# Adapter-MLP kernel with conditioned mixing: ordering of the GpSimd constant set-up in a hand-synchronised kernel

A Trainium2 kernel in raw Bass, reviewed for correctness before it was run.

## The reference

~~~python
import numpy as np
import jax
import jax.numpy as jnp
def _softmax(x, axis=-1):
    return jax.nn.softmax(x, axis=axis)
def _gelu(x):
    return jax.nn.gelu(x, approximate=True)
def _silu(x):
    return jax.nn.silu(x)
def _sigmoid(x):
    return jax.nn.sigmoid(x)
def _layernorm(x, axis=-1, eps=1e-05):
    m = jnp.mean(x, axis=axis, keepdims=True)
    v = jnp.var(x, axis=axis, keepdims=True)
    return (x - m) / jnp.sqrt(v + eps)
def _scatter_add(tgt, idx, src, axis=0):
    return tgt.at[idx].add(src)
def _segment_sum(src, seg, n):
    return jax.ops.segment_sum(src, seg, n)
kernel_name = 'mk_cond_resid_d2_seqx_r8_fa2a04'
def setup_inputs(seed: int=0):
    np.random.seed(seed)
    _w = jnp.asarray
    def _rec_inputs():
        import jax
        import jax.numpy as jnp
        _rk = jax.random.key(seed)
        x = -7.109e-05 + 0.9999 * jax.random.normal(jax.random.fold_in(_rk, 1), (64, 32, 256), jnp.float32)
        _lenS = 32 - jax.random.randint(jax.random.fold_in(_rk, 7), (64,), 0, max(1, 32 // 4) + 1, jnp.int32)
        _lenS2 = 32 - jax.random.randint(jax.random.fold_in(_rk, 8), (64,), 0, max(1, 32 // 4) + 1, jnp.int32)
        itok_B_1_198 = jax.random.randint(jax.random.fold_in(_rk, 11), (64,), 1, 199, jnp.int32)
        itok_B_0_7 = jax.random.randint(jax.random.fold_in(_rk, 12), (64,), 0, 8, jnp.int32)
        return (x, itok_B_1_198, itok_B_0_7)
    x, itok_B_1_198, itok_B_0_7 = _rec_inputs()
    def _L0_cond_setup():
        import jax, jax.numpy as jnp
        import numpy as np
        B, C, T = (128, 32, 256)
        S, D = (200, 32)
        key = jax.random.key(seed)
        k1, k2, k3 = jax.random.split(key, 3)
        x = jax.random.normal(k1, (B, C, T), dtype=jnp.float32)
        conditions = jax.random.randint(k2, (B,), 0, S, dtype=jnp.int64)
        weights = jax.random.normal(k3, (S, C, D), dtype=jnp.float32) / jnp.sqrt(jnp.float32(C))
        return {'x': x, 'conditions': conditions, 'weights': weights}
    _L0_cond_all = _L0_cond_setup()
    _L0_cond_in = {k: v for k, v in _L0_cond_all.items() if k in ('weights',)}
    del _L0_cond_all
    def _L1_cond_setup():
        import jax, jax.numpy as jnp
        import numpy as np
        def _lora_linear(x, W, A, B, adapter_indices):
            base = jnp.einsum('bsd,df->bsf', x, W)
            Ai = A[adapter_indices]
            Bi = B[adapter_indices]
            lora = jnp.einsum('bsr,brf->bsf', jnp.einsum('bsd,bdr->bsr', x, Ai), Bi)
            return base + lora
        key = jax.random.key(seed)
        ks = jax.random.split(key, 10)
        H, I, N, R = (256, 1024, 8, 16)
        B, S = (4, 256)
        std_h = 1.0 / np.sqrt(H)
        std_i = 1.0 / np.sqrt(I)
        x = jax.random.normal(ks[0], (B, S, H), dtype=jnp.float32)
        adapter_indices = jax.random.randint(ks[1], (B,), 0, N, dtype=jnp.int32)
        Wg = jax.random.normal(ks[2], (H, I), dtype=jnp.float32) * std_h
        Wu = jax.random.normal(ks[3], (H, I), dtype=jnp.float32) * std_h
        Wd = jax.random.normal(ks[4], (I, H), dtype=jnp.float32) * std_i
        Ag = jax.random.normal(ks[5], (N, H, R), dtype=jnp.float32) * std_h
        Bg = jnp.zeros((N, R, I), dtype=jnp.float32) + 0.01
        Au = jax.random.normal(ks[6], (N, H, R), dtype=jnp.float32) * std_h
        Bu = jnp.zeros((N, R, I), dtype=jnp.float32) + 0.01
        Ad = jax.random.normal(ks[7], (N, I, R), dtype=jnp.float32) * std_i
        Bd = jnp.zeros((N, R, H), dtype=jnp.float32) + 0.01
        return {'x': x, 'Wg': Wg, 'Wu': Wu, 'Wd': Wd, 'Ag': Ag, 'Bg': Bg, 'Au': Au, 'Bu': Bu, 'Ad': Ad, 'Bd': Bd, 'adapter_indices': adapter_indices}
    _L1_cond_all = _L1_cond_setup()
    _L1_cond_in = {k: v for k, v in _L1_cond_all.items() if k in ('Wg', 'Wu', 'Wd', 'Ag', 'Bg', 'Au', 'Bu', 'Ad', 'Bd')}
    del _L1_cond_all
    return {'x': x, 'itok_B_1_198': itok_B_1_198, 'itok_B_0_7': itok_B_0_7, 'L0_cond_weights': _L0_cond_in['weights'], 'L1_cond_Wg': _L1_cond_in['Wg'], 'L1_cond_Wu': _L1_cond_in['Wu'], 'L1_cond_Wd': _L1_cond_in['Wd'], 'L1_cond_Ag': _L1_cond_in['Ag'], 'L1_cond_Bg': _L1_cond_in['Bg'], 'L1_cond_Au': _L1_cond_in['Au'], 'L1_cond_Bu': _L1_cond_in['Bu'], 'L1_cond_Ad': _L1_cond_in['Ad'], 'L1_cond_Bd': _L1_cond_in['Bd']}
def reference(x, itok_B_1_198, itok_B_0_7, L0_cond_weights, L1_cond_Wg, L1_cond_Wu, L1_cond_Wd, L1_cond_Ag, L1_cond_Bg, L1_cond_Au, L1_cond_Bu, L1_cond_Ad, L1_cond_Bd):
    import jax
    import jax.numpy as jnp
    def _L0_cond_ref(x, conditions, weights):
        import jax, jax.numpy as jnp
        import numpy as np
        B, C, T = (128, 32, 256)
        S, D = (200, 32)
        w = weights[conditions]
        return jnp.einsum('bct,bcd->bdt', x, w)
    def _L1_cond_ref(x, Wg, Wu, Wd, Ag, Bg, Au, Bu, Ad, Bd, adapter_indices):
        import jax, jax.numpy as jnp
        import numpy as np
        def _lora_linear(x, W, A, B, adapter_indices):
            base = jnp.einsum('bsd,df->bsf', x, W)
            Ai = A[adapter_indices]
            Bi = B[adapter_indices]
            lora = jnp.einsum('bsr,brf->bsf', jnp.einsum('bsd,bdr->bsr', x, Ai), Bi)
            return base + lora
        gate = _lora_linear(x, Wg, Ag, Bg, adapter_indices)
        up = _lora_linear(x, Wu, Au, Bu, adapter_indices)
        h = jax.nn.silu(gate) * up
        return _lora_linear(h, Wd, Ad, Bd, adapter_indices)
    x = x + _L0_cond_ref(x, itok_B_1_198, L0_cond_weights)
    x = x + _L1_cond_ref(x, L1_cond_Wg, L1_cond_Wu, L1_cond_Wd, L1_cond_Ag, L1_cond_Bg, L1_cond_Au, L1_cond_Bu, L1_cond_Ad, L1_cond_Bd, itok_B_0_7)
    return x
_drawn_inputs = setup_inputs
def setup_inputs(seed=0):
    import zlib
    import numpy as np
    out = dict(_drawn_inputs(seed))
    spreads = {'L1_cond_Bg': (0.009999999776482582, 0.2),
     'L1_cond_Bu': (0.009999999776482582, 0.2),
     'L1_cond_Bd': (0.009999999776482582, 0.2)}
    factors = {}
    for name, (base, spread) in spreads.items():
        noise = np.random.default_rng([zlib.crc32(name.encode()), seed]).standard_normal(out[name].shape)
        drawn = base * np.exp(spread * noise) if base else spread * noise
        out[name] = jnp.asarray(drawn.astype(out[name].dtype))
    for name, factor in factors.items():
        out[name] = (out[name] * factor).astype(out[name].dtype)
    return out
~~~

## The kernel before

This version failed with a data race:

~~~text
RaceCondition: Serialization hazard (Pool instruction with Q7 core 0 writing SBUF partitions 96-111 then Pool instruction with Q7 core 6 writing SBUF partitions 96-111): the earlier instruction is Pool instruction #10 and engine Pool is only synchronized with Pool instructions through #9 when the current instruction issues; two Q7 cores both reading, or both writing, the same 16 SBUF partitions at the same time can corrupt data and hang the Pool engine (seen on trn2 hardware). Make the Pool engine wait for the earlier instruction's completion before it issues the current one.
Earlier instruction:
I-123 :  PL Iota wait:S[index_const_ready]>=4 out=[dt.float32@c_index_set+96:[[1, 32], [1, 1]]] pattern=[[0, 1]] base=0 channel_multiplier=1  update:S[index_const_ready]++1
Current instruction:
I-124 :  PL Memset out=[dt.float32@ident_set:[[128, 128], [1, 128]]] mode=Const constant=0  update:S[ident_memset]++1
~~~

~~~python
from contextlib import ExitStack
import concourse.bass as bass
from concourse import mybir
from concourse.alu_op_type import AluOpType as ALU
F32 = mybir.dt.float32
F32R = mybir.dt.float32r
I32 = mybir.dt.int32
U32 = mybir.dt.uint32
ACT = mybir.ActivationFunctionType
HI, LO = 0, 1
PASSES = ((HI, HI), (HI, LO), (LO, HI))
def cond_lora_block(
    nc: bass.Bass,
    x: bass.AP,
    condition: bass.AP,
    adapter: bass.AP,
    w_cond: bass.AP,
    Wg: bass.AP,
    Wu: bass.AP,
    Wd: bass.AP,
    Ag: bass.AP,
    Bg: bass.AP,
    Au: bass.AP,
    Bu: bass.AP,
    Ad: bass.AP,
    Bd: bass.AP,
    out: bass.AP,
):
    B, C, H = x.shape
    S = w_cond.shape[0]
    I = Wg.shape[1]
    N, _, R = Ag.shape
    P = 128
    TB = P // C
    TILES = B * C // P
    GT = 4
    T = GT * P
    GROUPS = TILES // GT
    GB = GT * TB
    HK = H // P
    Q = I // P
    WCH = 4
    WC = I // WCH
    QC = Q // WCH
    NR = N * R
    assert NR == P and T == 512 and TB * C == P and H == 256
    AC = 2 * HK + Q
    A_ROWS = N * AC
    RB = R // 4
    tiles_of = lambda ap: ap.rearrange("b c t -> (b c) t").rearrange("(j p) t -> p j t", p=P)
    x_dram = tiles_of(x)
    out_dram = tiles_of(out)
    w_rows = w_cond.rearrange("s c d -> (s c) d")
    with ExitStack() as ctx:
        def sb(name, shape, dt):
            return ctx.enter_context(nc.sbuf_tensor(name, shape, dt))
        def sem(name):
            return ctx.enter_context(nc.semaphore(name))
        ident = sb("ident", [P, P], F32)
        ident_r = sb("ident_r", [P, P], F32R)
        eye_c = sb("eye_c", [P, C], F32)
        p_index = sb("p_index", [P, 1], F32)
        c_index = sb("c_index", [P, 1], F32)
        cond_bc = sb("cond_bc", [P, B], I32)
        adapter_bc = sb("adapter_bc", [P, B], I32)
        w_row_index = sb("w_row_index", [P, TILES], U32)
        mask_d = sb("mask_d", [P, B], F32)
        mask_ge = sb("mask_ge", [P, B], F32)
        mask = sb("mask", [P, B], F32)
        x_raw = sb("x_raw", [P, GT, H], F32)
        xs = [sb(f"x_{s}", [P, GT, H], F32R) for s in ("hi", "lo")]
        w_gathered = sb("w_gathered", [P, TILES, C], F32)
        w_plus_i = sb("w_plus_i", [P, GT, C], F32)
        mix = [sb(f"mix_{s}", [P, GT, P], F32R) for s in ("hi", "lo")]
        x1 = [sb(f"x1_{s}", [P, HK, T], F32R) for s in ("hi", "lo")]
        w_raw = [sb(f"w_raw_{m}", [P, HK, I], F32) for m in ("g", "u")]
        w_gu = [[sb(f"w_{m}_{s}", [P, HK, I], F32R) for s in ("hi", "lo")] for m in ("g", "u")]
        wd = [sb(f"wd_{s}", [P, Q, H], F32R) for s in ("hi", "lo")]
        a_rows = sb("a_rows", [A_ROWS, P, R], F32)
        a_t = [sb(f"a_t_{s}", [P, AC, N, R], F32R) for s in ("hi", "lo")]
        b_raw = sb("b_raw", [P, 2 * I + H], F32)
        b_all = [sb(f"b_{s}", [P, 2 * I + H], F32R) for s in ("hi", "lo")]
        z32 = sb("z32", [P, T], F32)
        z = [[sb(f"z_{m}_{s}", [P, T], F32R) for s in ("hi", "lo")] for m in ("g", "u")]
        zd = [sb(f"zd_{s}", [P, T], F32R) for s in ("hi", "lo")]
        h32 = sb("h32", [P, 2, T], F32)
        h = [sb(f"h_{s}", [P, Q, T], F32R) for s in ("hi", "lo")]
        out_sb = sb("out_sb", [P, GT, H], F32)
        bank = [ctx.enter_context(nc.psum_tensor(f"bank{i}", [P, 512], F32)) for i in range(8)]
        ps_gate, ps_up, ps_out, ps_misc = bank[0:2], bank[2:4], bank[4:6], bank[6:8]
        wd_raw = w_raw[0][:, :, :].rearrange("p k n -> p (k n)").rearrange("p (q n) -> p q n", q=Q)
        cond_in = sem("cond_in")
        adapter_in = sem("adapter_in")
        x_in = sem("x_in")
        a_in = sem("a_in")
        w_in = [sem(f"w_in{c}") for c in range(WCH)]
        b_in = sem("b_in")
        wd_in = sem("wd_in")
        gathered = [sem(f"gathered{g}") for g in range(GROUPS)]
        consts_ready = sem("consts_ready")
        index_const_ready = sem("index_const_ready")
        ident_memset = sem("ident_memset")
        index_ready = sem("index_ready")
        eye_ready = sem("eye_ready")
        mix_zeroed = sem("mix_zeroed")
        mask_step = sem("mask_step")
        mask_ready = sem("mask_ready")
        ident_r_ready = sem("ident_r_ready")
        x_hi_ready = sem("x_hi_ready")
        x_lo_ready = sem("x_lo_ready")
        w_plus_i_ready = sem("w_plus_i_ready")
        mix_hi_ready = sem("mix_hi_ready")
        mix_ready = sem("mix_ready")
        a_turned = sem("a_turned")
        a_hi_ready = sem("a_hi_ready")
        a_ready = sem("a_ready")
        w_hi_ready = sem("w_hi_ready")
        w_ready = sem("w_ready")
        b_hi_ready = sem("b_hi_ready")
        b_ready = sem("b_ready")
        wd_hi_ready = sem("wd_hi_ready")
        wd_ready = sem("wd_ready")
        mixed = sem("mixed")
        x1_hi_ready = sem("x1_hi_ready")
        x1_ready = sem("x1_ready")
        z_done = sem("z_done")
        z_masked = sem("z_masked")
        z_hi_ready = sem("z_hi_ready")
        z_ready = sem("z_ready")
        gate_up_done = sem("gate_up_done")
        silu_done = sem("silu_done")
        h_done = sem("h_done")
        h_hi_ready = sem("h_hi_ready")
        h_ready = sem("h_ready")
        residual_done = sem("residual_done")
        zd_done = sem("zd_done")
        zd_masked = sem("zd_masked")
        zd_hi_ready = sem("zd_hi_ready")
        zd_ready = sem("zd_ready")
        out_done = sem("out_done")
        out_copied = sem("out_copied")
        out_stored = [sem(f"out_stored{b}") for b in range(2)]
        block = ctx.enter_context(nc.Block())
        def group_mask(g):
            return mask[:, bass.ds(g * GB, GB)].unsqueeze(2).to_broadcast([P, GB, C])
        def by_batch(ap):
            return ap.rearrange("p (b c) -> p b c", c=C)
        def a_source(b, first, n_chunks):
            v = bank[b][:, :].rearrange("p (r e) -> p r e", r=4)
            return v[:, :, first:first + N * n_chunks].rearrange("p r (n c) -> p n c r", n=N)
        def a_place(s, b, first, n_chunks):
            v = a_t[s][:, first:first + n_chunks, :, 4 * b:4 * b + 4]
            return v.rearrange("p c n r -> p n c r")
        A_PARTS = [(0, 0, HK), (N * HK, HK, HK), (2 * N * HK, 2 * HK, Q)]
        @block.sync
        def _(sp):
            sp.dma_start(cond_bc[:, :], condition.partition_broadcast(P)).then_inc(cond_in, 16)
            sp.dma_start(x_raw[:, :, :], x_dram[:, 0:GT, :]).then_inc(x_in, 16)
            for (row, _, k), A in zip(A_PARTS, (Ag, Au, Ad)):
                sp.dma_start(a_rows[row:row + N * k, :, :],
                             A.rearrange("n t r -> (n t) r").rearrange("(e p) r -> e p r", p=P)
                             ).then_inc(a_in, 16)
            for c in range(WCH):
                for m, W in enumerate((Wg, Wu)):
                    sp.dma_start(w_raw[m][:, :, c * WC:(c + 1) * WC],
                                 W.rearrange("(k p) n -> p k n", p=P)[:, :, c * WC:(c + 1) * WC]
                                 ).then_inc(w_in[c], 16)
            sp.wait_ge(w_ready, 2 * WCH)
            sp.dma_start(wd_raw, Wd.rearrange("(q p) n -> p q n", p=P)).then_inc(wd_in, 16)
            def store(g):
                for b in range(2):
                    sp.wait_ge(out_copied, 2 * g + b + 1)
                    sp.dma_start(out_dram[:, bass.ds(g * GT + 2 * b, 2), :],
                                 out_sb[:, 2 * b:2 * b + 2, :]).then_inc(out_stored[b], 16)
            with sp.Fori(0, GROUPS - 1) as g:
                sp.wait_ge(x_hi_ready, g + 1)
                sp.wait_ge(x_lo_ready, g + 1)
                sp.dma_start(x_raw[:, :, :], x_dram[:, bass.ds(g * GT + GT, GT), :]).then_inc(x_in, 16)
                store(g)
            store(GROUPS - 1)
            for b in range(2):
                sp.wait_ge(out_stored[b], 16 * GROUPS)
        @block.gpsimd
        def _(pool):
            nc.gpsimd.iota(p_index[:, :], [[0, 1]], base=0, channel_multiplier=1,
                           allow_small_or_imprecise_dtypes=True).then_inc(index_const_ready, 1)
            for q in range(TB):
                pool.wait_ge(index_const_ready, q + 1)
                nc.gpsimd.iota(c_index[q * C:(q + 1) * C, :], [[0, 1]], base=0, channel_multiplier=1,
                               allow_small_or_imprecise_dtypes=True).then_inc(index_const_ready, 1)
            nc.gpsimd.memset(ident[:, :], 0.0).then_inc(ident_memset, 1)
            pool.wait_ge(ident_memset, 1)
            nc.gpsimd.affine_select(out=ident[:, :], in_=ident[:, :], compare_op=ALU.not_equal, fill=1.0,
                                    base=0, pattern=[[-1, P]], channel_multiplier=1
                                    ).then_inc(consts_ready, 1)
            pool.wait_ge(index_ready, TB)
            for j in range(TILES):
                nc.gpsimd.indirect_dma_start(
                    w_gathered[:, j, :], None, w_rows,
                    bass.IndirectOffsetOnAxis(ap=w_row_index[:, j:j + 1], axis=0),
                ).then_inc(gathered[j // GT], 16)
                if j == GT - 1:
                    pool.wait_ge(x_hi_ready, 1)
                    nc.gpsimd.tensor_tensor(xs[LO][:, :, :], x_raw[:, :, :], xs[HI][:, :, :].bitcast(F32),
                                            ALU.subtract).then_inc(x_lo_ready, 1)
            def z_lo(g):
                for m in range(2):
                    pool.wait_ge(z_hi_ready, 2 * g + m + 1)
                    nc.gpsimd.tensor_tensor(z[m][LO][:, :], z32[:, :], z[m][HI][:, :].bitcast(F32),
                                            ALU.subtract).then_inc(z_ready, 1)
            for m in range(2):
                pool.wait_ge(b_hi_ready, m + 1)
                nc.gpsimd.tensor_tensor(b_all[LO][:, m * I:(m + 1) * I], b_raw[:, m * I:(m + 1) * I],
                                        b_all[HI][:, m * I:(m + 1) * I].bitcast(F32),
                                        ALU.subtract).then_inc(b_ready, 1)
            z_lo(0)
            pool.wait_ge(b_hi_ready, 3)
            nc.gpsimd.tensor_tensor(b_all[LO][:, 2 * I:], b_raw[:, 2 * I:],
                                    b_all[HI][:, 2 * I:].bitcast(F32), ALU.subtract).then_inc(b_ready, 1)
            def group(g, more):
                for i in range(Q):
                    pool.wait_ge(h_hi_ready, Q * g + i + 1)
                    nc.gpsimd.tensor_tensor(h[LO][:, i, :], h32[:, i % 2, :], h[HI][:, i, :].bitcast(F32),
                                            ALU.subtract).then_inc(h_ready, 1)
                    if more and i == 4:
                        pool.wait_ge(x_hi_ready, g + 2)
                        nc.gpsimd.tensor_tensor(xs[LO][:, :, :], x_raw[:, :, :],
                                                xs[HI][:, :, :].bitcast(F32),
                                                ALU.subtract).then_inc(x_lo_ready, 1)
                pool.wait_ge(zd_hi_ready, g + 1)
                nc.gpsimd.tensor_tensor(zd[LO][:, :], z32[:, :], zd[HI][:, :].bitcast(F32),
                                        ALU.subtract).then_inc(zd_ready, 1)
                if more:
                    z_lo(g + 1)
            with pool.Fori(0, GROUPS - 1) as g:
                group(g, True)
            group(GROUPS - 1, False)
        @block.scalar
        def _(act):
            act.dma_start(adapter_bc[:, :], adapter.partition_broadcast(P)).then_inc(adapter_in, 16)
            for m, Bm in enumerate((Bg, Bu, Bd)):
                act.dma_start(b_raw[:, m * I:m * I + Bm.shape[2]],
                              Bm.rearrange("n r i -> (n r) i")).then_inc(b_in, 16)
            def x_hi(g):
                act.wait_ge(x_in, 16 * g + 16)
                nc.scalar.copy(xs[HI][:, :, :], x_raw[:, :, :]).then_inc(x_hi_ready, 1)
            def x1_hi(g):
                for k in range(HK):
                    act.wait_ge(mixed, HK * g + k + 1)
                    nc.scalar.copy(x1[HI][:, k, :], ps_misc[k][:, :]).then_inc(x1_hi_ready, 1)
            def z_hi(g):
                for m in range(2):
                    act.wait_ge(z_masked, 2 * g + m + 1)
                    nc.scalar.copy(z[m][HI][:, :], z32[:, :]).then_inc(z_hi_ready, 1)
            def w_hi(c):
                act.wait_ge(w_in[c], 32)
                for m in range(2):
                    nc.scalar.copy(w_gu[m][HI][:, :, c * WC:(c + 1) * WC],
                                   w_raw[m][:, :, c * WC:(c + 1) * WC]).then_inc(w_hi_ready, 1)
            x_hi(0)
            for b in range(RB):
                act.wait_ge(a_turned, b + 1)
                for row, chunk, k in A_PARTS:
                    nc.scalar.copy(a_place(HI, b, chunk, k), a_source(b, row, k)).then_inc(a_hi_ready, 1)
            x1_hi(0)
            w_hi(0)
            act.wait_ge(b_in, 48)
            for m in range(2):
                nc.scalar.copy(b_all[HI][:, m * I:(m + 1) * I],
                               b_raw[:, m * I:(m + 1) * I]).then_inc(b_hi_ready, 1)
            z_hi(0)
            for c in range(1, WCH):
                w_hi(c)
            nc.scalar.copy(b_all[HI][:, 2 * I:], b_raw[:, 2 * I:]).then_inc(b_hi_ready, 1)
            act.wait_ge(wd_in, 16)
            nc.scalar.copy(wd[HI][:, :, :], wd_raw).then_inc(wd_hi_ready, 1)
            def group(g, more):
                for i in range(Q):
                    act.wait_ge(gate_up_done, Q * g + i + 1)
                    if i >= 2:
                        act.wait_ge(h_ready, Q * g + i - 1)
                    nc.scalar.activation(h32[:, i % 2, :], ps_gate[i % 2][:, :], ACT.Silu
                                         ).then_inc(silu_done, 1)
                    if more and i == 3:
                        x_hi(g + 1)
                    act.wait_ge(h_done, Q * g + i + 1)
                    nc.scalar.copy(h[HI][:, i, :], h32[:, i % 2, :]).then_inc(h_hi_ready, 1)
                if more:
                    x1_hi(g + 1)
                act.wait_ge(zd_masked, g + 1)
                nc.scalar.copy(zd[HI][:, :], z32[:, :]).then_inc(zd_hi_ready, 1)
                if more:
                    z_hi(g + 1)
            with act.Fori(0, GROUPS - 1) as g:
                group(g, True)
            group(GROUPS - 1, False)
        @block.vector
        def _(dve):
            for s in (HI, LO):
                nc.vector.memset(mix[s][:, :, :].bitcast(F32), 0.0).then_inc(mix_zeroed, 1)
            dve.wait_ge(index_const_ready, 1 + TB)
            dve.wait_ge(cond_in, 16)
            for q in range(TB):
                at = slice(q * C, (q + 1) * C)
                nc.vector.tensor_scalar(w_row_index[at, :], cond_bc[at, q::TB], float(C), c_index[at, :],
                                        ALU.mult, ALU.add).then_inc(index_ready, 1)
            dve.wait_ge(consts_ready, 1)
            for q in range(TB):
                at = slice(q * C, (q + 1) * C)
                nc.vector.tensor_copy(eye_c[at, :], ident[at, at]).then_inc(eye_ready, 1)
            nc.vector.tensor_copy(ident_r[:, :], ident[:, :]).then_inc(ident_r_ready, 1)
            dve.wait_ge(adapter_in, 16)
            nc.vector.tensor_scalar(mask_d[:, :], adapter_bc[:, :], -float(R), p_index[:, :],
                                    ALU.mult, ALU.add).then_inc(mask_step, 1)
            dve.wait_ge(mask_step, 1)
            nc.vector.tensor_scalar(mask_ge[:, :], mask_d[:, :], 0.0, None, ALU.is_ge).then_inc(mask_step, 1)
            dve.wait_ge(mask_step, 2)
            nc.vector.scalar_tensor_tensor(mask[:, :], mask_d[:, :], R - 0.5, mask_ge[:, :],
                                           ALU.is_lt, ALU.mult).then_inc(mask_ready, 1)
            def mix_parts(g):
                nc.vector.tensor_tensor(w_plus_i[:, :, :], w_gathered[:, bass.ds(g * GT, GT), :],
                                        eye_c[:, :].unsqueeze(1).to_broadcast([P, GT, C]),
                                        ALU.add).then_inc(w_plus_i_ready, 1)
                dve.wait_ge(w_plus_i_ready, g + 1)
                for q in range(TB):
                    at = slice(q * C, (q + 1) * C)
                    nc.vector.tensor_copy(mix[HI][at, :, at], w_plus_i[at, :, :]).then_inc(mix_hi_ready, 1)
                dve.wait_ge(mix_hi_ready, TB * g + TB)
                for q in range(TB):
                    at = slice(q * C, (q + 1) * C)
                    nc.vector.tensor_tensor(mix[LO][at, :, at], w_plus_i[at, :, :],
                                            mix[HI][at, :, at].bitcast(F32),
                                            ALU.subtract).then_inc(mix_ready, 1)
            def x1_lo(g):
                for k in range(HK):
                    dve.wait_ge(x1_hi_ready, HK * g + k + 1)
                    nc.vector.tensor_tensor(x1[LO][:, k, :], ps_misc[k][:, :], x1[HI][:, k, :].bitcast(F32),
                                            ALU.subtract).then_inc(x1_ready, 1)
            def z_mask(g, first):
                for m in range(2):
                    dve.wait_ge(z_done, 2 * g + m + 1)
                    if m == 1:
                        dve.wait_ge(z_ready, 2 * g + 1)
                    elif not first:
                        dve.wait_ge(zd_ready, g)
                    nc.vector.tensor_tensor(by_batch(z32[:, :]), by_batch(ps_misc[m][:, :]), group_mask(g),
                                            ALU.mult).then_inc(z_masked, 1)
            def w_lo(c):
                for m in range(2):
                    dve.wait_ge(w_hi_ready, 2 * c + m + 1)
                    nc.vector.tensor_tensor(w_gu[m][LO][:, :, c * WC:(c + 1) * WC],
                                            w_raw[m][:, :, c * WC:(c + 1) * WC],
                                            w_gu[m][HI][:, :, c * WC:(c + 1) * WC].bitcast(F32),
                                            ALU.subtract).then_inc(w_ready, 1)
            dve.wait_ge(mix_zeroed, 2)
            dve.wait_ge(eye_ready, TB)
            dve.wait_ge(gathered[0], 16 * GT)
            mix_parts(0)
            for b in range(RB):
                for n, (row, chunk, k) in enumerate(A_PARTS):
                    dve.wait_ge(a_hi_ready, len(A_PARTS) * b + n + 1)
                    nc.vector.tensor_tensor(a_place(LO, b, chunk, k), a_source(b, row, k),
                                            a_place(HI, b, chunk, k).bitcast(F32),
                                            ALU.subtract).then_inc(a_ready, 1)
            x1_lo(0)
            w_lo(0)
            dve.wait_ge(mask_ready, 1)
            z_mask(0, True)
            for c in range(1, WCH):
                w_lo(c)
            dve.wait_ge(wd_hi_ready, 1)
            nc.vector.tensor_tensor(wd[LO][:, :, :], wd_raw, wd[HI][:, :, :].bitcast(F32),
                                    ALU.subtract).then_inc(wd_ready, 1)
            for g in range(1, GROUPS):
                dve.wait_ge(gathered[g], 16 * GT)
            def group(g, more):
                for i in range(Q):
                    dve.wait_ge(silu_done, Q * g + i + 1)
                    nc.vector.tensor_tensor(h32[:, i % 2, :], h32[:, i % 2, :], ps_up[i % 2][:, :],
                                            ALU.mult).then_inc(h_done, 1)
                    if more and i == 2:
                        dve.wait_ge(mixed, HK * g + HK)
                        mix_parts(g + 1)
                if more:
                    x1_lo(g + 1)
                dve.wait_ge(zd_done, g + 1)
                nc.vector.tensor_tensor(by_batch(z32[:, :]), by_batch(ps_gate[0][:, :]), group_mask(g),
                                        ALU.mult).then_inc(zd_masked, 1)
                if more:
                    z_mask(g + 1, False)
                for b in range(2):
                    dve.wait_ge(out_done, 2 * g + b + 1)
                    dve.wait_ge(out_stored[b], 16 * g)
                    nc.vector.tensor_copy(out_sb[:, 2 * b:2 * b + 2, :].rearrange("p j t -> p (j t)"),
                                          ps_out[b][:, :]).then_inc(out_copied, 1)
            with dve.Fori(0, GROUPS - 1) as g:
                group(g, True)
            group(GROUPS - 1, False)
        @block.tensor
        def _(pe):
            pe.wait_ge(consts_ready, 1)
            pe.wait_ge(a_in, 48)
            for r in range(R):
                at = slice((r % 4) * P, (r % 4) * P + A_ROWS)
                last = nc.tensor.transpose(bank[r // 4][:, at], a_rows[:, :, r], ident[0:A_ROWS, 0:A_ROWS])
                if r % 4 == 3:
                    last.then_inc(a_turned, 1)
            def mm(o, lhsT, rhs, start, stop):
                return nc.tensor.matmul(o, lhsT, rhs, start=start, stop=stop, skip_group_check=True)
            def x1_half(g, k):
                for j in range(GT):
                    for n, (a, b) in enumerate(PASSES):
                        last = mm(ps_misc[k][:, j * P:(j + 1) * P], xs[a][:, j, k * P:(k + 1) * P],
                                  mix[b][:, j, :], j == 0 and n == 0, j == GT - 1 and n == 2)
                last.then_inc(mixed, 1)
            def mix_group(g):
                pe.wait_ge(x_lo_ready, g + 1)
                pe.wait_ge(mix_ready, TB * g + TB)
                for k in range(HK):
                    x1_half(g, k)
            def z_gate_up(g):
                pe.wait_ge(x1_ready, HK * g + HK)
                for m in range(2):
                    for k in range(HK):
                        for n, (a, b) in enumerate(PASSES):
                            last = mm(ps_misc[m][:, :],
                                      a_t[a][:, m * HK + k, :, :].rearrange("p n r -> p (n r)"),
                                      x1[b][:, k, :], k == 0 and n == 0, k == HK - 1 and n == 2)
                    last.then_inc(z_done, 1)
            mix_group(0)
            pe.wait_ge(a_ready, len(A_PARTS) * RB)
            z_gate_up(0)
            def gate_up(g, i):
                if i >= 2:
                    pe.wait_ge(h_done, Q * g + i - 1)
                pe.wait_ge(w_ready, 2 * (i // QC) + 2)
                at = slice(i * P, (i + 1) * P)
                for m, ps in enumerate((ps_gate, ps_up)):
                    for k in range(HK):
                        for n, (a, b) in enumerate(PASSES):
                            mm(ps[i % 2][:, :], w_gu[m][a][:, k, at], x1[b][:, k, :],
                               k == 0 and n == 0, False)
                    if i == 0:
                        pe.wait_ge(z_ready, 2 * g + m + 1)
                        pe.wait_ge(b_ready, m + 1)
                    bt = slice(m * I + i * P, m * I + (i + 1) * P)
                    for n, (a, b) in enumerate(PASSES):
                        last = mm(ps[i % 2][:, :], b_all[a][:, bt], z[m][b][:, :], False, n == 2)
                last.then_inc(gate_up_done, 1)
            def group(g, more):
                for i in range(Q):
                    gate_up(g, i)
                pe.wait_ge(ident_r_ready, 1)
                pe.wait_ge(out_copied, 2 * g)
                for j in range(GT):
                    for k in range(HK):
                        at = slice((j % 2) * H + k * P, (j % 2) * H + (k + 1) * P)
                        for s in (HI, LO):
                            last = mm(ps_out[j // 2][:, at], x1[s][:, k, j * P:(j + 1) * P], ident_r[:, :],
                                      j % 2 == 0 and k == 0 and s == HI, False)
                if more:
                    mix_group(g + 1)
                pe.wait_ge(h_done, Q * g + Q - 1)
                for i in range(Q):
                    pe.wait_ge(h_ready, Q * g + i + 1)
                    for n, (a, b) in enumerate(PASSES):
                        last = mm(ps_gate[0][:, :],
                                  a_t[a][:, 2 * HK + i, :, :].rearrange("p n r -> p (n r)"),
                                  h[b][:, i, :], i == 0 and n == 0, i == Q - 1 and n == 2)
                last.then_inc(zd_done, 1)
                if more:
                    z_gate_up(g + 1)
                pe.wait_ge(wd_ready, 1)
                for j in range(GT):
                    o = ps_out[j // 2][:, (j % 2) * H:(j % 2 + 1) * H]
                    tok = slice(j * P, (j + 1) * P)
                    for i in range(Q):
                        for a, b in PASSES:
                            mm(o, h[a][:, i, tok], wd[b][:, i, :], False, False)
                    if j == 0:
                        pe.wait_ge(zd_ready, g + 1)
                        pe.wait_ge(b_ready, 3)
                    for n, (a, b) in enumerate(PASSES):
                        last = mm(o, zd[a][:, tok], b_all[b][:, 2 * I:], False, j % 2 == 1 and n == 2)
                    if j % 2 == 1:
                        last.then_inc(out_done, 1)
            with pe.Fori(0, GROUPS - 1) as g:
                group(g, True)
            group(GROUPS - 1, False)
_INS = ["x", "itok_B_1_198", "itok_B_0_7", "L0_cond_weights", "L1_cond_Wg", "L1_cond_Wu", "L1_cond_Wd",
        "L1_cond_Ag", "L1_cond_Bg", "L1_cond_Au", "L1_cond_Bu", "L1_cond_Ad", "L1_cond_Bd"]
def kernel(**inputs):
    import numpy as _np
    import concourse.bacc as _bacc
    from concourse import mybir as _mybir
    from concourse.bass_utils import run_bass_kernel_spmd as _run
    nc = _bacc.Bacc("TRN2", target_bir_lowering=False, num_devices=1)
    arrays, args = {}, []
    for name in _INS:
        a = _np.ascontiguousarray(inputs[name])
        arrays[f"in_{name}_dram"] = a
        args.append(nc.dram_tensor(f"in_{name}_dram", a.shape, _mybir.dt.from_np(a.dtype),
                                   kind="ExternalInput").ap())
    out = nc.dram_tensor("out_dram", inputs["x"].shape, _mybir.dt.float32, kind="ExternalOutput").ap()
    cond_lora_block(nc, *args, out)
    r = _run(nc, [arrays], core_ids=[0])
    return r.results[0]["out_dram"]
~~~

## The change

The kernel folds the conditioned 32x32 mixing and its residual into one block-diagonal matmul. It then runs the LoRA gate/up/down MLP over four groups of 512 tokens, with every fp32 operand split into two float32r parts and multiplied in three passes. Engines are synchronised by hand with one semaphore per hand-over. This revision makes GpSimd wait for its last index iota before it clears the identity tile, so that two Q7 cores never write the same partitions at once.

~~~diff
--- before.py
+++ after.py
@@ -187,8 +187,9 @@
             for q in range(TB):
                 pool.wait_ge(index_const_ready, q + 1)
                 nc.gpsimd.iota(c_index[q * C:(q + 1) * C, :], [[0, 1]], base=0, channel_multiplier=1,
                                allow_small_or_imprecise_dtypes=True).then_inc(index_const_ready, 1)
+            pool.wait_ge(index_const_ready, 1 + TB)
             nc.gpsimd.memset(ident[:, :], 0.0).then_inc(ident_memset, 1)
             pool.wait_ge(ident_memset, 1)
             nc.gpsimd.affine_select(out=ident[:, :], in_=ident[:, :], compare_op=ALU.not_equal, fill=1.0,
                                     base=0, pattern=[[-1, P]], channel_multiplier=1
~~~

## The check

The check is the build for the chip, then a run in the instruction-level simulator with its race detector on. The run must end, and the outputs must be finite and agree with the reference within bounds. The ways it can end:

A. it passes
B. a data race: two accesses to the same memory (SBUF, PSUM or DRAM) that nothing orders, a PSUM bank conflict among them
C. a semaphore race: a wait that different increments can meet, or an increment or clear that is not ordered with a wait and can change what the wait sees
D. deadlock or hang: instructions wait on each other for ever, whether the build finds the cycle, the simulator stops, or the run times out
E. NaN or inf turns up in an output or on the way
F. wrong values: finite, but they differ from the reference by more than the check allows
G. a read of memory that was never written or still holds another tile's data, or an access out of bounds
H. the build refuses the kernel: no space, an operand or instruction that the hardware rules do not allow, or a check of the builder such as low-precision accumulation
I. the chip stops the program with an error

## The review, before the run

**The changed lines.** `index_const_ready` is raised only by Pool: once for `p_index` and TB=4 times for `c_index`, five in all. The new `pool.wait_ge(index_const_ready, 1 + TB)` waits for exactly five, so the 96-127 iota has finished before `memset(ident)`. The memset and `affine_select` are ordered by `ident_memset`. Every later Pool `tensor_tensor` covers 128 partitions from 0, so each core keeps its own partitions. The reported hazard is closed, and the wait cannot hang.

**Index and gather.** `w_row_index` is cond[4j+q]*32+c, at most 198*32+31=6367, below 6400 rows. Pool waits for `index_ready` 4. Each `gathered[g]` gets 4x16=64, and DVE waits for 64. Safe.

**Staging buffers.**
- `x_raw` is reloaded after `x_hi_ready` and `x_lo_ready` reach g+1.
- `xs` and `mix` are rewritten after `mixed` reaches 2g+2.
- `wd_raw` lies over `w_raw[0]`, and SP waits for `w_ready` 8, which is all eight DVE subtracts. Safe.

**z32, z, zd.** z(m=1) waits for `z_ready` 2g+1. The zd product follows `zd_done`, which PE raises only after it has waited for `z_ready` 2g+2. The next z waits for `zd_ready`. Safe.

**h32, h.** Reuse two steps later waits for `h_ready` Q*g+i-1. Across groups, `gate_up_done` follows PE's wait for `h_ready` Q*g+8. Safe.

**Main-loop banks.**
- Gate banks are read by ACT and up banks by DVE, and PE reuses them after `h_done`.
- For x1, ACT reads bank k, then DVE reads bank k after `x1_hi_ready`, while ACT is in the other bank.
- `ps_gate[0]` is reused for zd after `h_done` Q*g+7.
- `ps_out` waits for `out_copied` 2g. Its single start per bank clears the bits, so later column ranges overwrite first and then accumulate. Safe.

**Deadlock.** Tracing the prologue, group g and the last group shows no cycle. Stores end at 16*4=64 per half, as SP waits.

**Numerics and shapes.** The hi/lo split with three passes leaves a small error. The adapter mask tests 0 <= p-16a < 15.5. The A rows number 16+16+64=96, and the (n c) order matches `a_place`. SBUF needs about 194 KiB of roughly 208. No unwritten PSUM column is read.

**The least trusted place: the A-factor evacuation from banks 0-3.** PE releases a whole bank with `a_turned`. ACT then reads it in three instructions, one per entry of `A_PARTS`, each raising `a_hi_ready`, with no wait between them. DVE waits for `dve.wait_ge(a_hi_ready, len(A_PARTS) * b + n + 1)`.

Take b=0, n=0. DVE needs `a_hi_ready` >= 1 and then reads bank 0, columns 0-15 of each 128. ACT has gone straight on to its n=1 copy, columns 16-31 of the same bank, and then n=2, columns 32-95. Nothing makes ACT wait for DVE, and DVE has not waited for `a_hi_ready` 2 or 3. Both engines read bank 0 on all 128 partitions, unordered. The same happens in banks 1, 2 and 3.

The bytes are disjoint and both accesses are reads, so it is no ordinary data race. The Trainium skill's page on PSUM (Partial Sum Buffer) says, however, that ScalarE and VectorE accesses to one bank and 32-partition quadrant collide even when both read and their columns differ, and that colliding reads can return wrong data. Every other bank hand-over here is separated by bank; this one is separated only by column.

The earlier run stopped at Pool instruction #11, and this phase first needs the A loads, so that run probably did not reach it. Waiting for `len(A_PARTS) * (b + 1)` before DVE touches bank b would order the two. What remains open is whether the detector counts read against read. It already reports the comparable Q7 case "both reading", which makes that likely.

Chances: A 0.33, B 0.57, C 0.02, D 0.02, E 0.01, F 0.02, G 0.01, H 0.01, I 0.01.

Forecast: B

## The result

The version failed with a data race.

~~~text
PsumBankConflict: PSUM bank conflict (core 0): DVE READ(bank0) and the earlier Activation READ(bank0) both use PSUM bank 0, partitions 0-31, and nothing orders them: the earlier instruction is Activation instruction #8 and engine DVE is only synchronized with Activation instructions through #6. Two engines may not access one 2048-byte PSUM bank within the same 32-partition quadrant at the same time, reads included and whether or not their bytes overlap (here partitions 0-127 on Activation and 0-127 on DVE): the bank is one single-ported RAM per partition and the hardware does not arbitrate. On trn2 the NEFF runs to completion and NRT reports TRAINIUM_NC_ERROR_TYPE_PSUM_COLLISION (NRT_EXEC_COMPLETED_WITH_ERR, code 1004), a colliding read can return corrupted data and a colliding Activation or DVE write is mostly dropped; measured for every pairing of a PE write, an Activation read or write and a DVE read or write in one block, clean across quadrants and across banks. Order the two with a semaphore wait, or put them on different banks. (neuron-cc's scheduler fences such pairs, in a pass concourse does not run; Tile serializes the accesses to each PSUM bank.)
Prior Instruction I-279 : ACT TensorCopy out=[dt.float32r@a_t_hi_set+512:[[1536, 128], [16, 8], [128, 8], [1, 4]]] in=[dt.float32@bank0_set+32:[[512, 128], [1, 64], [128, 4]]]  update:S[a_hi_ready]++1
Current Instruction I-482 : DVE TensorTensor wait:S[a_hi_ready]>=1 out=[dt.float32r@a_t_lo_set:[[1536, 128], [16, 8], [128, 2], [1, 4]]] in=[dt.float32@bank0_set:[[512, 128], [1, 16], [128, 4]], dt.float32@a_t_hi_set:[[1536, 128], [16, 8], [128, 2], [1, 4]]] op=AluOpType.subtract  update:S[a_ready]++1
~~~

## The repair

A later version passed the same check. Against the failing version:

~~~diff
--- before.py
+++ after.py
@@ -358,8 +358,8 @@
             dve.wait_ge(gathered[0], 16 * GT)
             mix_parts(0)
             for b in range(RB):
-                for n, (row, chunk, k) in enumerate(A_PARTS):
-                    dve.wait_ge(a_hi_ready, len(A_PARTS) * b + n + 1)
+                dve.wait_ge(a_hi_ready, len(A_PARTS) * (b + 1))
+                for row, chunk, k in A_PARTS:
                     nc.vector.tensor_tensor(a_place(LO, b, chunk, k), a_source(b, row, k),
                                             a_place(HI, b, chunk, k).bitcast(F32),
                                             ALU.subtract).then_inc(a_ready, 1)
~~~

## Why

**The fault.** PE packs four transposes into each of banks 0 to 3 and releases a whole bank at once with `last.then_inc(a_turned, 1)`. ACT then reads that bank in three instructions, one per entry of `A_PARTS`, with nothing between them:

`nc.scalar.copy(a_place(HI, b, chunk, k), a_source(b, row, k)).then_inc(a_hi_ready, 1)`

DVE reads the same bank for the low part, and waits only for the matching entry:

`dve.wait_ge(a_hi_ready, len(A_PARTS) * b + n + 1)`

**The two instructions of the message.** With N=8, HK=2 and Q=8, `A_PARTS` is (0, 0, 2), (16, 2, 2), (32, 4, 8).
- I-482 reads `bank0_set` from offset 0, 16 elements per 128-column strip, and waits for `a_hi_ready` >= 1. That is b=0, n=0, since 3*0+0+1 = 1.
- I-279 reads `bank0_set+32`, 64 elements per strip, and writes `a_t_hi_set+512`. Row 32 is the third entry, and chunk 4 times N*R = 128 gives 512. That is b=0, n=2.

**The numbers #6 and #8.** The wait for 1 is met by ACT's first copy of bank 0, so the copy n=0 is instruction #6. The copy n=2 comes two later, which is #8. DVE is "only synchronized with Activation instructions through #6", so #7 and #8 are both unordered with it. ACT has no wait on DVE in this loop either.

The columns are disjoint and both accesses are reads. The rule goes by bank and 32-partition quadrant, so separate columns do not separate the accesses.

The same code leaves DVE's n=1 read unordered with ACT's n=2 read, and repeats the pattern in banks 1 to 3. The run stopped at the first report, so those cases are read from the code.

**The repair.** `dve.wait_ge(a_hi_ready, len(A_PARTS) * (b + 1))` makes DVE wait for 3, 6, 9 and 12. All three ACT reads of bank b are then finished before DVE touches it. While DVE works on bank b, ACT is past that bank: it is in a later bank of this loop or in the code after it, where `x1_hi(0)` reads banks 6 and 7. ACT next returns to banks 0 and 1 through `ps_gate`, after `gate_up_done`. PE raises that only after `pe.wait_ge(a_ready, len(A_PARTS) * RB)`, which means after all twelve DVE reads.

This is a real order, so it cures the fault. The ACT/DVE overlap inside one bank is gone, while overlap between neighbouring banks remains possible. The new `for row, chunk, k in A_PARTS:` only drops the counter that the old wait needed. The twelve increments of `a_ready` are unchanged.

**What is unrelated.** The change under review, `pool.wait_ge(index_const_ready, 1 + TB)`, answers the earlier Pool hazard, which does not return in this run. It does not touch these banks. The conflicting loop is identical in the version before, whose run stopped on Pool.

**Not settled.** The message names #8 and not #7, and does not say why. It reports missing order and does not give how long the two reads overlapped.

## On a chip

Yes, it can do harm on a chip: the Trainium skill's page on PSUM (Partial Sum Buffer) records that a ScalarE read and a VectorE read of one bank and quadrant raise a collision, with run status 1004 and wrong data in colliding readers, even at disjoint columns. Here that could put wrong values into the high or low parts of the A factors when the two reads overlap in time, and no line of the code prevents that overlap; this kernel itself was not run on a chip.

## The review in hindsight

The forecast was right, and so was the place. The deciding step was to count the wait against ACT's instructions and not only against the bytes: "Nothing makes ACT wait for DVE, and DVE has not waited for `a_hi_ready` 2 or 3." The review took b=0, n=0, listed the columns of all three pieces and applied the bank rule to two reads. The tool reported that DVE instruction against the third copy. The wait it proposed, `len(A_PARTS) * (b + 1)`, is the one in the repair.

It also closed the changed lines with a count of five increments against a wait for five, and then looked at code that the earlier run had probably not reached. That mattered, because the fault lay outside the diff.

One small gap: it worked out n=0 only and did not say that DVE's n=1 read has the same problem with ACT's n=2 copy. The repair covers both. Its remaining doubt, whether the detector counts read against read, is answered by the message: "reads included and whether or not their bytes overlap".

## What to carry to other kernels

When two engines evacuate one PSUM bank in several pieces, check the order for the whole bank and quadrant and not only for each piece's columns; by the Trainium skill's page on PSUM (Partial Sum Buffer) two reads collide as well. A wait that matches piece n of the consumer to piece n of the producer satisfies the data dependency but can leave the producer's next pieces running in the same bank. After a repair of an early failure, also review the phases that the failing run may never have reached, because a fault there can have been present all along.
